# Respacing the ternary weight preparation: later transposes and copies, a split compare on VectorE, earlier q/k split, and a later g3 load

A Trainium2 kernel in raw Bass, reviewed for correctness before it was run.

## The reference

~~~python
import numpy as np
import jax
import jax.numpy as jnp
def _softmax(x, axis=-1):
    return jax.nn.softmax(x, axis=axis)
def _gelu(x):
    return jax.nn.gelu(x, approximate=True)
def _silu(x):
    return jax.nn.silu(x)
def _sigmoid(x):
    return jax.nn.sigmoid(x)
def _layernorm(x, axis=-1, eps=1e-05):
    m = jnp.mean(x, axis=axis, keepdims=True)
    v = jnp.var(x, axis=axis, keepdims=True)
    return (x - m) / jnp.sqrt(v + eps)
def _scatter_add(tgt, idx, src, axis=0):
    return tgt.at[idx].add(src)
def _segment_sum(src, seg, n):
    return jax.ops.segment_sum(src, seg, n)
kernel_name = 'mk_adaln_ffn_d1_seqx_r8_5de5d0'
def setup_inputs(seed: int=0):
    np.random.seed(seed)
    _w = jnp.asarray
    def _rec_inputs():
        import jax
        import jax.numpy as jnp
        _rk = jax.random.key(seed)
        x = 7.22e-05 + 1 * jax.random.normal(jax.random.fold_in(_rk, 1), (32, 32, 256), jnp.float32)
        _lenS = 32 - jax.random.randint(jax.random.fold_in(_rk, 7), (32,), 0, max(1, 32 // 4) + 1, jnp.int32)
        _lenS2 = 32 - jax.random.randint(jax.random.fold_in(_rk, 8), (32,), 0, max(1, 32 // 4) + 1, jnp.int32)
        cond_2048 = 0.0061147 + 1.02565 * jax.random.normal(jax.random.fold_in(_rk, 11), (32, 256), jnp.float32)
        return (x, cond_2048)
    x, cond_2048 = _rec_inputs()
    def _L0_cond_setup():
        import jax, jax.numpy as jnp
        import numpy as np
        DIM = 256
        H = 16
        DH = 128
        INNER = H * DH
        MLP = 4 * DIM
        B, T = (2, 256)
        EPS = 1e-06
        def _ln(x):
            mu = jnp.mean(x, axis=-1, keepdims=True)
            var = jnp.var(x, axis=-1, keepdims=True)
            return (x - mu) * jax.lax.rsqrt(var + EPS)
        key = jax.random.key(seed)
        ks = jax.random.split(key, 12)
        s = 0.02
        return {'x': jax.random.normal(ks[0], (B, T, DIM), jnp.float32), 'timestep_embed': jax.random.normal(ks[1], (B, DIM), jnp.float32), 'ada_w': jax.random.normal(ks[2], (DIM, 6 * DIM), jnp.float32) * s, 'ada_b': jnp.zeros((6 * DIM,), jnp.float32), 'qkv_w': jax.random.normal(ks[3], (DIM, 3 * INNER), jnp.float32) * s, 'qkv_b': jnp.zeros((3 * INNER,), jnp.float32), 'out_w': jax.random.normal(ks[4], (INNER, DIM), jnp.float32) * s, 'out_b': jnp.zeros((DIM,), jnp.float32), 'ffn_w1': jax.random.normal(ks[5], (DIM, MLP), jnp.float32) * s, 'ffn_b1': jnp.zeros((MLP,), jnp.float32), 'ffn_w2': jax.random.normal(ks[6], (MLP, DIM), jnp.float32) * s, 'ffn_b2': jnp.zeros((DIM,), jnp.float32)}
    _L0_cond_all = _L0_cond_setup()
    _L0_cond_in = {k: v for k, v in _L0_cond_all.items() if k in ('ada_w', 'ada_b', 'qkv_w', 'qkv_b', 'out_w', 'out_b', 'ffn_w1', 'ffn_b1', 'ffn_w2', 'ffn_b2')}
    del _L0_cond_all
    def _L0_ffn_setup():
        import jax, jax.numpy as jnp
        import numpy as np
        EPS = 1e-08
        def _rmsnorm(x, g):
            return g * (x * jax.lax.rsqrt(jnp.mean(x * x, axis=-1, keepdims=True) + EPS))
        def _act_quant(x):
            scale = 127.0 / jnp.clip(jnp.max(jnp.abs(x), axis=-1, keepdims=True), 0.0001, None)
            y = jnp.clip(jnp.round(x * scale), -128, 127) / scale
            return x + jax.lax.stop_gradient(y - x)
        def _ternary_quant(w):
            s = jnp.mean(jnp.abs(w))
            wq = jnp.round(jnp.tanh(w / (s + EPS))) * jnp.arctanh(s)
            return w + jax.lax.stop_gradient(wq - w)
        def _linear_bit(x, w, g):
            xq = _act_quant(_rmsnorm(x, g))
            wq = _ternary_quant(w)
            return jnp.einsum('bsd,od->bso', xq, wq)
        key = jax.random.key(seed)
        k = jax.random.split(key, 4)
        B, S, D, H = (4, 256, 256, 1024)
        std_up = float(np.sqrt(2.0 / (D + H)))
        std_dn = float(np.sqrt(2.0 / (H + D)))
        return {'x': jax.random.normal(k[0], (B, S, D), dtype=jnp.float32), 'w1': jax.random.normal(k[1], (H, D), dtype=jnp.float32) * std_up, 'g1': jnp.ones((D,), dtype=jnp.float32), 'w2': jax.random.normal(k[2], (H, D), dtype=jnp.float32) * std_up, 'g2': jnp.ones((D,), dtype=jnp.float32), 'w3': jax.random.normal(k[3], (D, H), dtype=jnp.float32) * std_dn, 'g3': jnp.ones((H,), dtype=jnp.float32)}
    _L0_ffn_all = _L0_ffn_setup()
    _L0_ffn_in = {k: v for k, v in _L0_ffn_all.items() if k in ('w1', 'g1', 'w2', 'g2', 'w3', 'g3')}
    del _L0_ffn_all
    return {'x': x, 'cond_2048': cond_2048, 'L0_cond_ada_w': _L0_cond_in['ada_w'], 'L0_cond_ada_b': _L0_cond_in['ada_b'], 'L0_cond_qkv_w': _L0_cond_in['qkv_w'], 'L0_cond_qkv_b': _L0_cond_in['qkv_b'], 'L0_cond_out_w': _L0_cond_in['out_w'], 'L0_cond_out_b': _L0_cond_in['out_b'], 'L0_cond_ffn_w1': _L0_cond_in['ffn_w1'], 'L0_cond_ffn_b1': _L0_cond_in['ffn_b1'], 'L0_cond_ffn_w2': _L0_cond_in['ffn_w2'], 'L0_cond_ffn_b2': _L0_cond_in['ffn_b2'], 'L0_ffn_w1': _L0_ffn_in['w1'], 'L0_ffn_g1': _L0_ffn_in['g1'], 'L0_ffn_w2': _L0_ffn_in['w2'], 'L0_ffn_g2': _L0_ffn_in['g2'], 'L0_ffn_w3': _L0_ffn_in['w3'], 'L0_ffn_g3': _L0_ffn_in['g3']}
def reference(x, cond_2048, L0_cond_ada_w, L0_cond_ada_b, L0_cond_qkv_w, L0_cond_qkv_b, L0_cond_out_w, L0_cond_out_b, L0_cond_ffn_w1, L0_cond_ffn_b1, L0_cond_ffn_w2, L0_cond_ffn_b2, L0_ffn_w1, L0_ffn_g1, L0_ffn_w2, L0_ffn_g2, L0_ffn_w3, L0_ffn_g3):
    import jax
    import jax.numpy as jnp
    def _L0_cond_ref(x, timestep_embed, ada_w, ada_b, qkv_w, qkv_b, out_w, out_b, ffn_w1, ffn_b1, ffn_w2, ffn_b2):
        import jax, jax.numpy as jnp
        import numpy as np
        DIM = 256
        H = 16
        DH = 128
        INNER = H * DH
        MLP = 4 * DIM
        B, T = (2, 256)
        EPS = 1e-06
        def _ln(x):
            mu = jnp.mean(x, axis=-1, keepdims=True)
            var = jnp.var(x, axis=-1, keepdims=True)
            return (x - mu) * jax.lax.rsqrt(var + EPS)
        Bc, Tc, D = x.shape
        ada = (timestep_embed @ ada_w + ada_b)[:, None, :]
        shift1, scale1, gate1, shift2, scale2, gate2 = jnp.split(ada, 6, axis=-1)
        x1 = _ln(x) * (1.0 + scale1) + shift1
        qkv = (x1 @ qkv_w + qkv_b).reshape(Bc, Tc, 3, H, DH)
        q, k, v = (qkv[:, :, 0], qkv[:, :, 1], qkv[:, :, 2])
        scale = DH ** (-0.5)
        attn = jnp.einsum('bthd,bshd->bhts', q, k) * scale
        attn = jax.nn.softmax(attn, axis=-1)
        attn_out = jnp.einsum('bhts,bshd->bthd', attn, v).reshape(Bc, Tc, INNER)
        attn_out = attn_out @ out_w + out_b
        x = x + gate1 * attn_out
        x2 = _ln(x) * (1.0 + scale2) + shift2
        h = jax.nn.gelu(x2 @ ffn_w1 + ffn_b1, approximate=False)
        x = x + gate2 * (h @ ffn_w2 + ffn_b2)
        return x
    def _L0_ffn_ref(x, w1, g1, w2, g2, w3, g3):
        import jax, jax.numpy as jnp
        import numpy as np
        EPS = 1e-08
        def _rmsnorm(x, g):
            return g * (x * jax.lax.rsqrt(jnp.mean(x * x, axis=-1, keepdims=True) + EPS))
        def _act_quant(x):
            scale = 127.0 / jnp.clip(jnp.max(jnp.abs(x), axis=-1, keepdims=True), 0.0001, None)
            y = jnp.clip(jnp.round(x * scale), -128, 127) / scale
            return x + jax.lax.stop_gradient(y - x)
        def _ternary_quant(w):
            s = jnp.mean(jnp.abs(w))
            wq = jnp.round(jnp.tanh(w / (s + EPS))) * jnp.arctanh(s)
            return w + jax.lax.stop_gradient(wq - w)
        def _linear_bit(x, w, g):
            xq = _act_quant(_rmsnorm(x, g))
            wq = _ternary_quant(w)
            return jnp.einsum('bsd,od->bso', xq, wq)
        swish = jax.nn.silu(_linear_bit(x, w1, g1))
        x_v = _linear_bit(x, w2, g2)
        h = swish * x_v
        return _linear_bit(h, w3, g3)
    x = x + _L0_ffn_ref(_L0_cond_ref(x, cond_2048, L0_cond_ada_w, L0_cond_ada_b, L0_cond_qkv_w, L0_cond_qkv_b, L0_cond_out_w, L0_cond_out_b, L0_cond_ffn_w1, L0_cond_ffn_b1, L0_cond_ffn_w2, L0_cond_ffn_b2), L0_ffn_w1, L0_ffn_g1, L0_ffn_w2, L0_ffn_g2, L0_ffn_w3, L0_ffn_g3)
    return x
_drawn_inputs = setup_inputs
def setup_inputs(seed=0):
    import zlib
    import numpy as np
    out = dict(_drawn_inputs(seed))
    spreads = {'L0_cond_ada_b': (0.0, 0.1),
     'L0_cond_qkv_b': (0.0, 0.1),
     'L0_cond_out_b': (0.0, 0.1),
     'L0_cond_ffn_b1': (0.0, 0.31),
     'L0_cond_ffn_b2': (0.0, 0.1),
     'L0_ffn_g1': (1.0, 0.2),
     'L0_ffn_g2': (1.0, 0.2),
     'L0_ffn_g3': (1.0, 0.2)}
    factors = {}
    for name, (base, spread) in spreads.items():
        noise = np.random.default_rng([zlib.crc32(name.encode()), seed]).standard_normal(out[name].shape)
        drawn = base * np.exp(spread * noise) if base else spread * noise
        out[name] = jnp.asarray(drawn.astype(out[name].dtype))
    for name, factor in factors.items():
        out[name] = (out[name] * factor).astype(out[name].dtype)
    return out
~~~

## The kernel before

This version passed the check below.

Parts that the change does not touch are left out, as marked.

~~~python
from contextlib import ExitStack
import concourse.bass as bass
from concourse import mybir
F32 = mybir.dt.float32
F32R = mybir.dt.float32r
BF16 = mybir.dt.bfloat16
F16 = mybir.dt.float16
FP8 = mybir.dt.float8e4
ALU = mybir.AluOpType
ACT = mybir.ActivationFunctionType
AX = mybir.AxisListType
P = 128
LN_EPS = 1e-6
RMS_EPS = 1e-8
QUANT_FLOOR = 1e-4
QUANT_CAP = 127.0 / QUANT_FLOOR
ROWS = 1.5 * 2.0 ** 10
ROUND = 1.5 * 2.0 ** 23 + 0x6600
ATANH_HALF = 0.5493061443340549
TERN_ORDER = (2, 0, 1)
SIZE = {F32: 4, F32R: 4, BF16: 2, F16: 2, FP8: 1}
class Count:
    def __init__(self, sem):
        self.sem, self.n = sem, 0
    def up(self, instruction):
        instruction.then_inc(self.sem, 1)
        self.n += 1
        return self.n
ROW = 1024
STEP = 64
# ... lines 31 to 46 left out
def adaln_bitffn(nc, x, cond, ada_w, ada_b, qkv_w, qkv_b, out_w, out_b, ffn_w1, ffn_b1, ffn_w2, ffn_b2,
                 w1, g1, w2, g2, w3, g3, out):
    NB, TB, D = x.shape
    T = NB * TB
    NT = T // P
    KD = D // P
    INNER = out_w.shape[0]
    DH = P
    H = INNER // DH
    HG = 4
    NG = H // HG
    GC = HG * DH
    MLP = ffn_w1.shape[1]
    MT = MLP // P
    BPT = P // TB
    SM_SCALE = float(DH) ** -0.5
    QT = 2 * P
    NQ = T // QT
    QB = QT // TB
    NPROJ = HG + 2
    ADA_COPIES = 4
    HALVES = 2
    HW = GC // HALVES
    MC = MLP // 2
    HALF = 2 * NQ
    NU = 2 * HALF
    assert NG == 4 and NQ == 4 and KD == 2
    TERN_UNITS = (3, 5, 6)
    V_LAST = range(2, HALF)
    def group(u):
        return 2 * (u // HALF) + u % 2
    def quarter(u):
        return u % HALF // 2
    x_d = x.rearrange("b t d -> (b t) d").rearrange("(n p) d -> p n d", p=P)
    out_d = out.rearrange("b t d -> (b t) d").rearrange("(n p) d -> p n d", p=P)
    adaw_d = ada_w.rearrange("(k p) c -> p k c", p=P)
    qkvw_d = qkv_w.rearrange("(k p) c -> p k c", p=P)
    wo_d = out_w.rearrange("(g h d e) c -> g h e d c", g=NG, h=HG, d=HG)
    ffn1_d = ffn_w1.rearrange("(k p) c -> p k c", p=P)
    ffn2_d = ffn_w2.rearrange("(m p) c -> p m c", p=P)
    tern_d = [w1.rearrange("(n p) d -> p n d", p=P), w2.rearrange("(n p) d -> p n d", p=P),
              w3.rearrange("(n p) h -> p n h", p=P)]
    gate_rows_d = nc.dram_tensor("gate_rows_scratch", (NB, 2 * D), F32, kind="Internal").ap()
    gate_tiles_d = gate_rows_d.rearrange("(t j) c -> j t c", j=BPT)
    def row(ap1d, n=P):
        return ap1d.rearrange("(a c) -> a c", a=1).broadcast_to([n, ap1d.shape[0]])
    with ExitStack() as ctx:
        floor = Floor(nc)
        sb, at = floor.new, floor.at
        def sem(name):
            return ctx.enter_context(nc.semaphore(name))
# ... lines 98 to 111 left out
        CH = 2 * KD * HW
        VW = KD * GC
        SLOT = HALVES * CH
        WO = SLOT + VW
# ... lines 116 to 139 left out
        NBIAS = 6 * KD + 3 * H + MT
# ... lines 141 to 217 left out
        proj_banks, att_banks, wide_banks = [ctx.enter_context(nc.psum_tensor(name, [P, 2, 512], F32))
                                             for name in ("proj_banks", "att_banks", "wide_banks")]
        proj_bank, att_bank, wide_bank = [[pair[:, i, :] for i in range(2)] for pair in (proj_banks, att_banks, wide_banks)]
        out_bank, turn_bank = [ctx.enter_context(nc.psum_tensor(name, [P, 512], F32)) for name in ("out_bank", "turn_bank")]
# ... lines 222 to 237 left out
        END_Z = [(b, t, c) for b in (NQ - 2, NQ - 1) for t in range(2) for c in range(2)]
# ... lines 239 to 383 left out
        def _(sp):
# ... lines 385 to 396 left out
            def load_bv(g):
                c0 = 2 * INNER + g * GC
                sp.dma_start(bv_row[:, g % 2, :], row(qkv_b[c0:c0 + GC])).then_inc(bv_in[g % 2], 16)
            def qk_split(g, c):
                sp.wait_ge(qk_hi, HALVES * g + c + 1)
                sp.wait_ge(qk_lo, HALVES * g + c + 1)
            def v_split(g):
                sp.wait_ge(vw_hi, g + 1)
# ... lines 405 to 431 left out
            for g in range(4):
                sp.dma_start(ada_bias[g * NB:(g + 1) * NB, :], row(ada_b[(2 + g) * D:(3 + g) * D], NB)).then_inc(
                    gate_bias_in, 16)
            for i in range(2, NQ):
                load_x(i, x_in[i])
            load_bv(1)
            for dst, src in ((out_b_row[:, :], out_b), (b2_row[:, :], ffn_b2), (g12_row[:, 0, :], g1),
                             (g12_row[:, 1, :], g2)):
                sp.dma_start(dst, row(src)).then_inc(rows_in, 16)
            wo_split(0)
            load_wo(1)
            for c in range(HALVES):
                qk_split(1, c)
            sp.dma_start(tern_stage[2], tern_d[2]).then_inc(tern_in[2], 16)
            sp.wait_ge(rows_mm, 1)
            sp.dma_start(tern_stage[0], tern_d[0]).then_inc(tern_in[0], 16)
            sp.wait_ge(rows_made, 1)
            for i, g in enumerate((0, 3)):
# ... lines 450 to 452 left out
            load_gate(gate1, 0, 0, gate1_in)
            sp.dma_start(tern_stage[1], tern_d[1]).then_inc(tern_in[1], 16)
            v_split(1)
            wo_split(1)
            sp.dma_start(f1_stage, ffn1_d).then_inc(f1_in, 16)
            sp.wait_ge(tern_ready, 1)
            for c in range(HALVES):
                load_qk(2, c)
            sp.wait_ge(gate1_read, 1)
# ... lines 462 to 465 left out
            sp.wait_ge(gate1_read, 2)
            load_gate(gate1, 0, 2, gate1_in)
            sp.wait_ge(x_turned, NQ)
            load_gate(gate2, 1, 0, gate2_in)
            sp.wait_ge(v_kept, 2 * (HALF - 1))
            load_bv(2)
            for c in range(HALVES):
                qk_split(2, c)
                load_qk(3, c)
            sp.wait_ge(gate1_read, 3)
            load_gate(gate1, 0, 3, gate1_in)
            v_split(2)
            load_v(3)
            sp.wait_ge(tern_ready, 2)
            sp.dma_start(f2_stage, ffn2_d).then_inc(f2_in, 16)
            sp.wait_ge(tern_turned, 2 * len(TERN_ORDER))
            sp.dma_start(g3_row[:, :], row(g3)).then_inc(g3_in, 16)
            sp.wait_ge(v_kept, 2 * HALF)
            load_bv(3)
            wo_split(2)
            load_wo(3)
            sp.wait_ge(gate1_read, 4)
            load_gate(gate1, 0, 0, gate1_in)
            def store(b):
                for t in range(2):
                    if b == NQ - 3:
                        sp.wait_ge(mid_ready, 1)
                    else:
                        sp.wait_ge(out_ready, 2 * (b if b < NQ - 3 else b - 1) + t + 1)
                    sp.dma_start(out_d[:, 2 * b + t:2 * b + t + 1, :], xin[:, 2 * b + t:2 * b + t + 1, :]).then_inc(
                        out_sent, 16)
            for b in range(NQ):
                if 1 <= b < NQ - 1:
                    sp.wait_ge(ffn2_read, b)
                    load_gate(gate2, 1, b, gate2_in)
                sp.wait_ge(res_done, b + 1)
                load_x(b, x_again[b])
                if b < NQ - 1:
                    load_gate(gate1, 0, b + 1, gate1_in)
# ... lines 505 to 512 left out
        def _(pe):
            def three_pass(dst, pairs, start=True, stop=True, late=None, each=None):
                hi = [(a, c) for a, b, c, d in pairs]
                left_lo = [(b, c) for a, b, c, d in pairs]
# ... lines 517 to 525 left out
                return mm
            def qk_unit(u, h, late=None):
                g, Q, c, r = group(u), quarter(u), h // (HG // HALVES), h % (HG // HALVES)
                hi, lo = w_hi[g % 2], w_lo[g % 2]
                if r == (1 if u == 1 and c == 0 else 0):
                    pe.wait_ge(qk_hi, HALVES * g + c + 1)
                    if late is None:
                        late = ("lhsT", (qk_lo, HALVES * g + c + 1))
                    else:
                        pe.wait_ge(qk_lo, HALVES * g + c + 1)
                if h >= 2:
                    pe.wait_ge(qk_kept, 2 * HG * u + (4 if u == 1 else 2 * (h - 1)))
# ... lines 538 to 563 left out
            def first_qk_unit(u):
                Q = quarter(u)
                pe.wait_ge(x1_hi_made, Q + 1)
                qk_unit(u, 0, ("rhs", (x1_lo_made, Q + 1)))
            def v_unit(u, t):
# ... lines 569 to 573 left out
                else:
                    pe.wait_ge(qk_kept, 2 * HG * (u + 1) - (0 if u in V_LAST else 2 - 2 * t))
                tok = slice(t * P, (t + 1) * P)
                cols = [slice(SLOT + k * GC, SLOT + (k + 1) * GC) for k in range(KD)]
                three_pass(v_bank(u, t),
                           [(x1_hi[:, Q, k, tok], x1_lo[:, Q, k, tok], w_hi[g % 2][:, cols[k]], w_lo[g % 2][:, cols[k]])
                            for k in range(KD)], late=("rhs", (vw_lo, g + 1)) if t == 0 else None).then_inc(projected, 1)
            def score(u):
                pe.wait_ge(qk_kept, 2 * HG * (u + 1))
                if u not in V_LAST:
                    pe.wait_ge(v_kept, 2 * u + 1)
                for t in range(2):
                    for h in range(HG):
                        cols = slice((t * HG + h) * TB, (t * HG + h + 1) * TB)
                        for j in range(BPT):
                            tok = slice(t * P + j * TB, t * P + (j + 1) * TB)
                            mm = pe.matmul(packed(u)[j * TB:(j + 1) * TB, cols], q_t[:, h, tok], k_t[:, h, tok],
                                           start=True, stop=True)
                mm.then_inc(scored, 1)
            def attend(u):
                pe.wait_ge(v_kept, 2 * u + 2)
                pe.wait_ge(probs_turned, u + 1)
                if u > 0:
                    pe.wait_ge(at_lo_made, 2 * u)
                if u == 1:
                    pe.wait_ge(rows_made, 1)
                    pe.wait_ge(ada_made, 4)
                elif u in TERN_UNITS:
                    pe.wait_ge(tern_kept, 2 * TERN_UNITS.index(u) + 2)
                elif u == NU - 1:
                    pe.wait_ge(shifted, NU)
                    pe.wait_ge(v_kept, 2 * NU)
                elif u > HALF:
                    a = (u - HALF) // 2 - 2
                    if u % 2 == 0 and a >= 0:
                        pe.wait_ge(h_ready, 4 * a + 4)
                    elif u % 2 == 1 and u > HALF + 1:
                        pe.wait_ge(gelu_done, MT * ((u - HALF) // 2))
                        if a >= 0:
                            pe.wait_ge(out_ready, 2 * a + 2)
                for t in range(2):
                    for h in range(HG):
                        for j in range(BPT):
                            r = slice(j * TB, (j + 1) * TB)
# ... lines 618 to 621 left out
            def out_proj(u, t):
# ... lines 623 to 631 left out
                three_pass(out_bank[:, t * D:(t + 1) * D],
                           [(at_hi[:, t, d, :], at_lo[:, t, d, :], wo_hi[g % 2][:, d, :], wo_lo[g % 2][:, d, :])
                            for d in range(HG)], start=(j == 0 and t == 0), stop=(j == 1 and t == 1),
                           late=("lhsT", (at_lo_made, 2 * u + 2)) if t == 0 else None).then_inc(out_mm, 1)
            def ada_cols(dst, first, loaded, columns, copies=1, last=True):
                n = copies * NB
# ... lines 638 to 647 left out
            def condition_rows():
                pe.wait_ge(ada2_in, 16)
                pe.wait_ge(at_lo_made, 2)
                for k in range(KD):
                    for g in range(4):
# ... lines 653 to 672 left out
                mm.then_inc(x_turned, 1)
            def tern_total(p):
                i = TERN_ORDER[p]
                pe.wait_ge(abs_ready, p + 1)
                if p < 2:
                    pe.wait_ge(x1_lo_made, p + 3)
                else:
                    pe.wait_ge(abs_read, p)
                pe.matmul(turn_bank[:, i:i + 1], ones[:, :], abs_sum[:, i:i + 1], start=True, stop=True).then_inc(abs_total, 1)
            def tern_turn(p):
                pe.wait_ge(tern_ready, p + 1)
                if p == 0:
                    pe.wait_ge(ident_h_made, 1)
                else:
                    pe.wait_ge(tern_kept, 2 * p)
                pe.wait_ge(at_lo_made, 2 * TERN_UNITS[p])
                for b in range(2):
                    dst = wide_bank[b][:, :].bitcast(F16)
                    for m in range(MT):
                        c0 = b * MLP + m * P if TERN_ORDER[p] == 2 else m * D + b * P
                        mm = pe.transpose(dst[:, m * P:(m + 1) * P], tern[p % 2][:, c0:c0 + P], ident_h[:, :])
                    mm.then_inc(tern_turned, 1)
            def x2_turn(b):
                pe.wait_ge(xn2_ready, 2 * b + 2)
                if b >= 1:
                    pe.wait_ge(q_kept, 2 * b)
                for k in range(KD):
                    for j in range(2):
                        mm = pe.transpose(turn_bank[:, k * QT + j * P:k * QT + (j + 1) * P],
                                          xn2[:, j, k * P:(k + 1) * P], ident[:, :])
                mm.then_inc(x2_turned, 1)
            def end_x2_turn(b, t):
                pe.wait_ge(xn2_ready, 2 * b + t + 1)
                pe.wait_ge(at_lo_made, 2 * NU)
                for k in range(KD):
                    mm = pe.transpose(att_bank[t][:, k * P:(k + 1) * P], xn2[:, t, k * P:(k + 1) * P], ident[:, :])
# ... lines 709 to 728 left out
            def ffn2(b, t):
# ... lines 730 to 737 left out
                three_pass(turn_bank[:, t * D:(t + 1) * D],
                           [(h_hi[:, m, tok], h_lo[:, m, tok], f2_hi[:, m, :], f2_lo[:, m, :])
                            for m in range(MT)],
                           late=("lhsT", *lows) if t == 0 else None,
                           each=(h_hi_made, (MT // 2) * b) if t == 0 else None).then_inc(ffn2_mm, 1)
            def late_ffn2(b, t, j):
                if j == 0 and t == 0:
                    pe.wait_ge(at_lo_made, 2 * NU)
                pe.wait_ge(h_hi_made, (MT // 2) * b + j + 1)
                low = (h_lo_made, (MT // 2) * b + j + 1) if j < 2 else (h_lo_dve, j - 1)
# ... lines 748 to 769 left out
            def q_turn(b, t, bank=turn_bank, xg=xg, alone=False, free=False):
# ... lines 771 to 787 left out
                mm.then_inc(q_turned, 1)
            def z_product(b, t, c, banks=wide_bank, held=None):
                if c == 0:
                    pe.wait_ge(q_kept, 2 * b + t + 1)
# ... lines 792 to 812 left out
            def hq_turn(b, t, rows, bank=turn_bank):
# ... lines 814 to 819 left out
                else:
                    pe.wait_ge(at_lo_made, 2 * (HALF + 2 * b + 5))
                for m in range(MT):
                    mm = pe.transpose(bank[:, :].bitcast(F16)[:, m * P:(m + 1) * P], rounded(rows[:, m * P:(m + 1) * P]),
# ... lines 824 to 856 left out
            opening_qk()
            for u in range(HALF):
                if u > 0 and u % 2 == 0:
                    first_qk_unit(u)
                elif u > 1:
                    qk_unit(u, 0)
                if u > 0:
                    qk_unit(u, 1)
                if u == 1:
                    qk_unit(u, 0)
                if u == 2:
                    x_turn(2)
                    rows_turn()
                if u == 1:
                    attend(0)
                if u - 1 in TERN_UNITS:
                    tern_turn(TERN_UNITS.index(u - 1))
                if u > 2:
                    for t in range(2):
                        out_proj(u - 2, t)
                qk_unit(u, 2)
                qk_unit(u, HG - 1)
                if u in V_LAST:
                    attend(u - 1)
                    score(u)
                    if u in (2, 4, 5):
                        tern_total((2, 4, 5).index(u))
                    elif u == 3:
                        x_turn(3)
                v_unit(u, 0)
                v_unit(u, 1)
                if u not in V_LAST:
                    score(u)
                if u == 0:
                    x_turn(1)
                elif u == 1:
                    for t in range(2):
                        out_proj(0, t)
                    condition_rows()
            for q in range(NQ):
# ... lines 897 to 912 left out
                if a >= 0:
                    pe.wait_ge(at_lo_made, 2 * u)
                    z_product(a, 0, 0)
                out_proj(u - 1, 1)
# ... lines 917 to 919 left out
                u = u + 1
                qk_unit(u, 0)
                if a >= 0:
                    z_product(a, 1, 0)
                qk_unit(u, 1)
                if a >= 0:
                    z_product(a, 1, 1)
                qk_unit(u, 2)
                qk_unit(u, 3)
                if b >= 0:
                    x2_turn(b)
                attend(u - 1)
                v_unit(u, 0)
                v_unit(u, 1)
                score(u)
                out_proj(u - 1, 0)
                if u < NU - 1:
                    if b >= 0:
                        pe.wait_ge(at_lo_made, 2 * u)
                        ffn1(b, range(MT // 2))
                    out_proj(u - 1, 1)
                    if b >= 0:
                        ffn1(b, [MT // 2])
                    if a >= 0:
                        hq_turn(a, 0, h_tiles[0])
                    if b >= 0:
                        ffn1(b, range(MT // 2 + 1, MT))
                    if a >= 0:
                        last_of_pair(a, b, 0)
                        hq_turn(a, 1, h_tiles[1], att_bank[0])
                    if q == 1:
# ... lines 951 to 958 left out
            out_proj(NU - 2, 1)
            pe.wait_ge(at_lo_made, 2 * (NU - 1))
            ffn1(a, range(0, 3))
            attend(NU - 1)
# ... lines 963 to 1052 left out
        def _(dve):
# ... lines 1054 to 1111 left out
            def late_conditions():
                src = wide_bank[0][:, 0:KD * P].rearrange("p (k g b) -> p k g b", k=KD, g=4)
                dve.wait_ge(rows_turned, 1)
                dve.tensor_scalar(ada_t[:, 3 * KD:4 * KD, :], src[:, :, 2, :], 1.0, None, ALU.add).then_inc(ada_made, 1)
                dve.tensor_copy(ada_t[:, 2 * KD:3 * KD, :], src[:, :, 1, :]).then_inc(ada_made, 1)
            def low_qk(c):
# ... lines 1118 to 1120 left out
            def opening_x():
# ... lines 1122 to 1134 left out
                low_qk(1)
            def split_qk(g, c):
                s = slice(c * CH, (c + 1) * CH)
                dve.wait_ge(qkw_in[c], 32 * (g + 1))
                if g >= 2:
                    dve.wait_ge(projected, NPROJ * (g + 4) + 2 * (c + 1))
                dve.tensor_copy(w_hi[g % 2][:, s], stage[:, s]).then_inc(qk_hi, 1)
            def split_v(g):
                dve.wait_ge(vw_in, 16 * (g + 1))
                if g >= 2:
                    dve.wait_ge(projected, NPROJ * (g + 5))
                dve.tensor_copy(w_hi[g % 2][:, SLOT:], stage[:, SLOT:WO]).then_inc(vw_hi, 1)
            def tern_thresholds(p):
                i = TERN_ORDER[p]
                mean = abs_mean[:, i:i + 1]
                dve.wait_ge(abs_total, p + 1)
                dve.tensor_scalar(mean, turn_bank[:, i:i + 1], 1.0 / (MLP * D), None, ALU.mult).then_inc(abs_read, 1)
                dve.wait_ge(abs_read, p + 1)
                for j, sign in enumerate((ATANH_HALF, -ATANH_HALF)):
                    n = own.up(dve.tensor_scalar(thr[:, i, j:j + 1], mean, RMS_EPS, sign, ALU.add, ALU.mult))
                return n
            def tern_make(p, n):
                i, dst = TERN_ORDER[p], tern[p % 2]
                after(n)
                if p >= 2:
                    dve.wait_ge(tern_turned, 2 * (p - 1))
                n = own.up(dve.tensor_scalar(dst, tern_stage[i], thr[:, i, 1:2], None, ALU.is_lt))
                after(n)
                dve.scalar_tensor_tensor(dst, tern_stage[i], thr[:, i, 0:1], dst, ALU.is_gt,
                                         ALU.subtract).then_inc(tern_ready, 1)
            def tern_ratio():
                n = own.up(dve.tensor_scalar(ratio[:, :, 0], abs_mean[:, :], -1.0, 1.0, ALU.mult, ALU.add))
                after(n)
                n = own.up(dve.reciprocal(ratio[:, :, 1], ratio[:, :, 0]))
                after(n)
                n = own.up(dve.tensor_scalar(ratio[:, :, 0], abs_mean[:, :], 1.0, None, ALU.add))
                after(n)
                dve.tensor_tensor(ratio[:, :, 0], ratio[:, :, 0], ratio[:, :, 1], ALU.mult).then_inc(ratio_ready, 1)
            def keep_v(u, t):
                dve.wait_ge(projected, NPROJ * u + HG + t + 1)
                dve.wait_ge(bv_in[u % 2], 16 * (1 + u // HALF))
                if u > 0:
                    dve.wait_ge(attended, 2 * u - 1 + t)
# ... lines 1178 to 1207 left out
            def at_low(u, p):
                dve.wait_ge(at_hi_made, 2 * u + p + 1)
                dve.tensor_tensor(att_to(at_lo, p), att_from(u, p), att_to(at_hi, p).bitcast(F32),
                                  ALU.subtract).then_inc(at_lo_made, 1)
            def attention_tail(u):
                at_turn(u - 1, 0)
# ... lines 1214 to 1224 left out
            def residual_gate(b, xa=xa):
                dve.wait_ge(gate1_in, 16 * BPT * (NQ + b + 1))
                dve.wait_ge(out_mm, 2 * (HALF + 2 * b + 2))
                if xa is not late_xa:
                    dve.wait_ge(acc_done, NQ)
# ... lines 1230 to 1420 left out
            opening_x()
            for u in range(HALF):
                if u == 0:
                    x_stats(1)
                    x_norm(1)
                    for t in range(2):
                        keep_v(0, t)
                    softmax_shift(0)
                else:
                    softmax_norm(u - 1)
                if u == 1:
                    x1_make(1)
                elif u in (2, 4):
                    if u == 2:
                        late_conditions()
                    x1_make(u // 2 + 1)
                elif u == 3:
                    x_norm(3)
                    tern_make(0, tern_thresholds(0))
                elif u == 5:
                    tern_make(1, tern_thresholds(1))
                elif u == 6:
                    tern_make(2, n)
                elif u == 7:
                    tern_ratio()
                    split_v(2)
                    split_qk(3, 0)
                if u > 0:
                    attention_tail(u)
                if u == 5:
                    n = tern_thresholds(2)
                elif u == 7:
                    split_qk(3, 1)
                elif u == 6:
                    for c in range(HALVES):
                        split_qk(2, c)
                if u == 1:
                    for i in range(2, NQ):
                        x_stats(i)
                    x_norm(2)
                    condition_bias()
            dve.wait_ge(rows_in, 16 * 4)
            softmax_norm(HALF - 1)
            for q in range(NQ):
                u, b, a = HALF + 2 * q, q - 1, q - 2
                if a >= 0:
                    ffn_residual(a)
                    dve.wait_ge(g_scaled, 2)
                    weighed = [quantise_weigh(a, t) for t in range(2)]
                for p in range(2):
                    at_turn(u - 1, p)
                if a >= 0:
                    ffn_after(weighed[0])
                    quantise_round(a, 0, quantise_amax(0))
                    ffn_after(weighed[1])
                if a == 0:
                    keep_v(u, 0)
                    for p in range(2):
                        at_low(u - 1, p)
                    softmax_shift(u)
                    quantise_deq(a, 0)
                    quantise_round(a, 1, quantise_amax(1))
                elif a == 1:
                    maxima = quantise_amax(1)
                    at_low(u - 1, 0)
                    keep_v(u, 0)
                    at_low(u - 1, 1)
                    quantise_round(a, 1, maxima)
                    softmax_shift(u)
                    quantise_deq(a, 0)
                else:
                    if q == 0:
                        split_v(3)
                    keep_v(u, 0)
                    for p in range(2):
                        at_low(u - 1, p)
                if a >= 0:
                    quantise_deq(a, 1)
                    hidden(a, 0, 0)
                keep_v(u, 1)
                if a < 0:
                    softmax_shift(u)
                if b >= 0:
                    residual_gate(b)
                if a >= 0:
                    hidden(a, 0, 1)
                if b >= 0:
                    residual_add(b)
                    residual_stats(b)
                if a >= 0:
                    softmax_sum(u)
                    hidden(a, 1, 0)
                u = u + 1
                if b >= 0:
                    x2_norm(b)
                if a < 0:
                    softmax_sum(u - 1)
                softmax_scale(u - 1)
# ... lines 1519 to 1632 left out
            dve.tensor_scalar(late_hqt[1][:, MT // 2:, :], end_half_bank[1][1][:, 0:D].bitcast(F16).rearrange(
                "p (m t) -> p m t", m=MT // 2), -ROWS, None, ALU.add).then_inc(half_kept_dve, 1)
            for i, src in enumerate((*end_last_bank[0], *end_last_bank[1])):
                dve.wait_ge(last_mm, 2 * a + i + 1)
                output(a + i // 2, i % 2, src[:, 0:D])
        @block.scalar
        def _(act):
# ... lines 1640 to 1675 left out
            def tern_abs(p):
                i = TERN_ORDER[p]
                act.wait_ge(tern_in[i], 16)
                if p >= 1:
                    act.wait_ge(abs_ready, p)
                act.activation(abs_dump[:, :], tern_stage[i], ACT.Abs, accum_out=abs_sum[:, i:i + 1]).then_inc(abs_ready, 1)
            def tern_keep(p, b):
                i = TERN_ORDER[p]
                act.wait_ge(tern_turned, 2 * p + b + 1)
                src = wide_bank[b][:, :].bitcast(F16)
                if i < 2:
                    act.copy(w12t[:, i, b, :], src, saturate=False).then_inc(tern_kept, 1)
                else:
                    act.copy(w3t[:, :, b * P:(b + 1) * P], src.rearrange("p (m c) -> p m c", m=MT),
                             saturate=False).then_inc(tern_kept, 1)
            def high_f1():
                act.wait_ge(f1_in, 16)
# ... lines 1693 to 1695 left out
            def high_f2():
                act.wait_ge(f2_in, 16)
                act.wait_ge(tern_turned, 4)
                for j in range(2):
                    m = slice(j * MT // 2, (j + 1) * MT // 2)
# ... lines 1701 to 1717 left out
            def h_high(b, j):
# ... lines 1719 to 1721 left out
                act.copy(h_hi[:, 2 * j:2 * j + 2, :], hf(2 * j, 2)).then_inc(h_hi_made, 1)
            def square(b, t, xa=xa, others=None):
                act.wait_ge(xc_ready, b + 1)
                if 2 * b + t > 0:
# ... lines 1726 to 1737 left out
            def scale_rows():
                act.wait_ge(rows_in, 16 * 4)
                act.activation(g12_row[:, :, :], g12_row[:, :, :], ACT.Copy, scale=QUANT_CAP).then_inc(g_scaled, 1)
                act.wait_ge(g3_in, 16)
                act.activation(g3_row[:, :], g3_row[:, :], ACT.Copy, scale=QUANT_CAP).then_inc(g_scaled, 1)
            def keep_q(b, t, bank=turn_bank):
                act.wait_ge(q_turned, 2 * b + t + 1)
# ... lines 1745 to 1754 left out
            def end_silu(i):
# ... lines 1756 to 1761 left out
                act.activation(late_swish[:, i % 4, :], end_z_banks[i][0][:, :], ACT.Silu,
                               scale=deq[:, b % 2, t, 0:1]).then_inc(silu_done, 1)
            def square_hidden(b, t, h=None, others=None):
                act.wait_ge(h_ready, 4 * b + 2 * t + 2)
                act.wait_ge(sq_ready, others or 2 * b + 2)
# ... lines 1767 to 1775 left out
            act.wait_ge(ident_made, 2)
            load_table(ACT.Exp)
            act.wait_ge(turned0, 1)
            act.copy(cond_t[:, :, :].rearrange("p k b -> p (k b)"), proj_bank[0][:, 0:KD * NB]).then_inc(cols_made, 1)
            act.wait_ge(turned0, 2)
            act.copy(bias_cols[:, :], att_bank[0][:, 0:NBIAS]).then_inc(cols_made, 1)
            high_qk(0, 0)
            act.wait_ge(x1_ready, 1)
            act.copy(x1_hi[:, 0], x2).then_inc(x1_hi_made, 1)
            high_qk(0, 1)
            act.wait_ge(cols_made, 2)
            for u in range(HALF):
                if u == 1:
                    exponent(0)
                for h in ((1, 0, 2, 3) if u == 1 else range(HG)):
                    if h == 2 and u - 1 in TERN_UNITS:
                        for b in range(2):
                            tern_keep(TERN_UNITS.index(u - 1), b)
                    if h == 2 and u > 2 and u % 2 == 1:
                        acc_keep(u // 2 - 1)
                    keep_qk(u, h)
                    if h == 0 and u < 2:
                        high_v(u)
                        if u == 1:
                            high_wo(0)
                    elif u == 2 and h == 1:
                        tern_abs(0)
                if u > 0:
                    at_high(u - 1, 0)
                    if u in V_LAST:
                        exponent(u)
                    at_high(u - 1, 1)
                if u == 0:
                    for c in range(HALVES):
                        high_qk(1, c)
                if u == 1:
                    exponent(1)
                    high_wo(1)
                elif u == 2:
                    tern_abs(1)
                elif u == 3:
                    tern_abs(2)
                elif u == 4:
                    high_f1()
                elif u == 7:
                    act.wait_ge(ratio_ready, 1)
                    act.activation(alpha[:, :], ratio[:, :, 0], ACT.Ln).then_inc(ln_done, 1)
                    act.wait_ge(ln_done, 1)
                    act.activation(alpha_q[:, :], alpha[:, :], ACT.Copy, scale=0.5 / 127.0 / QUANT_CAP).then_inc(ln_done, 1)
                    load_table(ACT.Exp)
            for q in range(NQ):
                u, b, a = HALF + 2 * q, q - 1, q - 2
                if a >= 0:
                    load_table(ACT.Exp)
                for h in range(HG):
                    keep_qk(u, h)
                    if a >= 0 and h == 0:
                        for t in range(2):
                            square(a, t)
                    elif h >= 2:
                        at_high(u - 1, h - 2)
                if q == 0:
                    high_wo(2)
                if a >= 0:
                    keep_q(a, 0)
                exponent(u)
                if a >= 0:
                    load_table(ACT.Silu)
                    silu(a, 0, 0)
                    keep_q(a, 1)
                    silu(a, 0, 1)
# ... lines 1847 to 1953 left out
        def _(pool):
# ... lines 1955 to 1967 left out
            def low_half(g, c):
                s = slice(c * CH, (c + 1) * CH)
                pool.wait_ge(qk_hi, HALVES * g + c + 1)
                pool.tensor_tensor(w_lo[g % 2][:, s], stage[:, s], w_hi[g % 2][:, s].bitcast(F32),
                                   ALU.subtract).then_inc(qk_lo, 1)
# ... lines 1973 to 2002 left out
            def x2_rstd(b):
                pool.wait_ge(var2_ready, 2 * b + 2)
                pool.tensor_scalar(var_eps2[:, :], mv2[:, :, 1], LN_EPS, None, ALU.add).then_inc(eps_added, 1)
                pool.wait_ge(eps_added, NQ + b + 1)
                inv_sqrt(rstd2[:, :], var_eps2[:, :], rstd2_ready)
# ... lines 2008 to 2043 left out
            def hidden_weigh(b, t):
                pool.wait_ge(g_scaled, 2)
                pool.wait_ge(hsq_ready, 2 * b + t + 1)
                pool.tensor_tensor(h_tiles[t], h_tiles[t], g3_row[:, :], ALU.mult).then_inc(g_weighed, 1)
            x_rstd(0)
            pool.wait_ge(qk_lo, HALVES)
            low_v(0)
            x_rstd(1)
# ... lines 2052 to 2087 left out
            def end_weigh(i, dst, h):
                q, t, c = END_Z[i]
                cols = slice(c * MC, (c + 1) * MC)
                pool.wait_ge(h_ready, 4 * (NQ - 2) + i + 1)
                pool.tensor_tensor(dst[:, cols], h[:, cols], g3_row[:, cols], ALU.mult).then_inc(h_weighted, 1)
            x2_rstd(b)
            pool.wait_ge(rows_weighed, 1)
# ... lines 2095 to 2115 left out
_INS = ["x", "cond_2048", "L0_cond_ada_w", "L0_cond_ada_b", "L0_cond_qkv_w", "L0_cond_qkv_b", "L0_cond_out_w",
        "L0_cond_out_b", "L0_cond_ffn_w1", "L0_cond_ffn_b1", "L0_cond_ffn_w2", "L0_cond_ffn_b2", "L0_ffn_w1",
        "L0_ffn_g1", "L0_ffn_w2", "L0_ffn_g2", "L0_ffn_w3", "L0_ffn_g3"]
_OUT = ((32, 32, 256), "float32")
def kernel(**inputs):
# ... lines 2121 to 2125 left out
    for name in _INS:
        a = np.ascontiguousarray(inputs[name])
        arrays[f"in_{name}"] = a
        args.append(nc.dram_tensor(f"in_{name}", a.shape, mybir.dt.from_np(a.dtype), kind="ExternalInput").ap())
    shape, dtype = _OUT
    args.append(nc.dram_tensor("out_0", shape, mybir.dt.from_np(np.dtype(dtype)), kind="ExternalOutput").ap())
# ... lines 2132 to 2135 left out
~~~

## The change

The change spreads the ternarisation of the three FFN weight matrices over more attention units, so that no unit carries a whole threshold, compare, transpose and copy chain. The two VectorE compares of each matrix become `tern_below` and `tern_make`, issued in different units. The TensorE transposes move to units 5, 7 and 9, with ScalarE copying each pair out of `wide_bank` before the next `attend` takes the banks. The group-2 q/k split starts one step earlier, and the `g3_row` load moves behind the last transpose that still reads the space it takes.

~~~diff
--- before.py
+++ after.py
@@ -70,9 +70,9 @@
     MC = MLP // 2
     HALF = 2 * NQ
     NU = 2 * HALF
     assert NG == 4 and NQ == 4 and KD == 2
-    TERN_UNITS = (3, 5, 6)
+    TERN_UNITS = (5, 7, HALF + 1)
     V_LAST = range(2, HALF)
     def group(u):
         return 2 * (u // HALF) + u % 2
     def quarter(u):
@@ -477,16 +477,16 @@
             v_split(2)
             load_v(3)
             sp.wait_ge(tern_ready, 2)
             sp.dma_start(f2_stage, ffn2_d).then_inc(f2_in, 16)
-            sp.wait_ge(tern_turned, 2 * len(TERN_ORDER))
-            sp.dma_start(g3_row[:, :], row(g3)).then_inc(g3_in, 16)
             sp.wait_ge(v_kept, 2 * HALF)
             load_bv(3)
             wo_split(2)
             load_wo(3)
             sp.wait_ge(gate1_read, 4)
             load_gate(gate1, 0, 0, gate1_in)
+            sp.wait_ge(tern_turned, 2 * len(TERN_ORDER))
+            sp.dma_start(g3_row[:, :], row(g3)).then_inc(g3_in, 16)
             def store(b):
                 for t in range(2):
                     if b == NQ - 3:
                         sp.wait_ge(mid_ready, 1)
@@ -597,10 +597,12 @@
                     pe.wait_ge(at_lo_made, 2 * u)
                 if u == 1:
                     pe.wait_ge(rows_made, 1)
                     pe.wait_ge(ada_made, 4)
-                elif u in TERN_UNITS:
-                    pe.wait_ge(tern_kept, 2 * TERN_UNITS.index(u) + 2)
+                elif u + 1 in TERN_UNITS[:2]:
+                    pe.wait_ge(tern_kept, 2 * TERN_UNITS.index(u + 1) + 2)
+                elif u == TERN_UNITS[2]:
+                    pe.wait_ge(tern_kept, 2 * len(TERN_UNITS))
                 elif u == NU - 1:
                     pe.wait_ge(shifted, NU)
                     pe.wait_ge(v_kept, 2 * NU)
                 elif u > HALF:
@@ -684,9 +686,9 @@
                 if p == 0:
                     pe.wait_ge(ident_h_made, 1)
                 else:
                     pe.wait_ge(tern_kept, 2 * p)
-                pe.wait_ge(at_lo_made, 2 * TERN_UNITS[p])
+                pe.wait_ge(at_lo_made, 2 * TERN_UNITS[p] - (2 if TERN_UNITS[p] in V_LAST else 0))
                 for b in range(2):
                     dst = wide_bank[b][:, :].bitcast(F16)
                     for m in range(MT):
                         c0 = b * MLP + m * P if TERN_ORDER[p] == 2 else m * D + b * P
@@ -868,10 +870,10 @@
                     x_turn(2)
                     rows_turn()
                 if u == 1:
                     attend(0)
-                if u - 1 in TERN_UNITS:
-                    tern_turn(TERN_UNITS.index(u - 1))
+                if u in TERN_UNITS:
+                    tern_turn(TERN_UNITS.index(u))
                 if u > 2:
                     for t in range(2):
                         out_proj(u - 2, t)
                 qk_unit(u, 2)
@@ -931,8 +933,10 @@
                 attend(u - 1)
                 v_unit(u, 0)
                 v_unit(u, 1)
                 score(u)
+                if u in TERN_UNITS:
+                    tern_turn(TERN_UNITS.index(u))
                 out_proj(u - 1, 0)
                 if u < NU - 1:
                     if b >= 0:
                         pe.wait_ge(at_lo_made, 2 * u)
@@ -1152,14 +1156,16 @@
                 dve.wait_ge(abs_read, p + 1)
                 for j, sign in enumerate((ATANH_HALF, -ATANH_HALF)):
                     n = own.up(dve.tensor_scalar(thr[:, i, j:j + 1], mean, RMS_EPS, sign, ALU.add, ALU.mult))
                 return n
-            def tern_make(p, n):
+            def tern_below(p, n):
                 i, dst = TERN_ORDER[p], tern[p % 2]
                 after(n)
                 if p >= 2:
                     dve.wait_ge(tern_turned, 2 * (p - 1))
-                n = own.up(dve.tensor_scalar(dst, tern_stage[i], thr[:, i, 1:2], None, ALU.is_lt))
+                return own.up(dve.tensor_scalar(dst, tern_stage[i], thr[:, i, 1:2], None, ALU.is_lt))
+            def tern_make(p, n):
+                i, dst = TERN_ORDER[p], tern[p % 2]
                 after(n)
                 dve.scalar_tensor_tensor(dst, tern_stage[i], thr[:, i, 0:1], dst, ALU.is_gt,
                                          ALU.subtract).then_inc(tern_ready, 1)
             def tern_ratio():
@@ -1432,16 +1438,19 @@
                     x1_make(1)
                 elif u in (2, 4):
                     if u == 2:
                         late_conditions()
+                    else:
+                        tern_make(0, below)
                     x1_make(u // 2 + 1)
                 elif u == 3:
                     x_norm(3)
-                    tern_make(0, tern_thresholds(0))
+                    below = tern_below(0, tern_thresholds(0))
                 elif u == 5:
-                    tern_make(1, tern_thresholds(1))
+                    below = tern_below(1, tern_thresholds(1))
                 elif u == 6:
-                    tern_make(2, n)
+                    tern_make(1, below)
+                    split_qk(2, 0)
                 elif u == 7:
                     tern_ratio()
                     split_v(2)
                     split_qk(3, 0)
@@ -1451,17 +1460,17 @@
                     n = tern_thresholds(2)
                 elif u == 7:
                     split_qk(3, 1)
                 elif u == 6:
-                    for c in range(HALVES):
-                        split_qk(2, c)
+                    split_qk(2, 1)
                 if u == 1:
                     for i in range(2, NQ):
                         x_stats(i)
                     x_norm(2)
                     condition_bias()
             dve.wait_ge(rows_in, 16 * 4)
             softmax_norm(HALF - 1)
+            below = tern_below(2, n)
             for q in range(NQ):
                 u, b, a = HALF + 2 * q, q - 1, q - 2
                 if a >= 0:
                     ffn_residual(a)
@@ -1499,8 +1508,10 @@
                     hidden(a, 0, 0)
                 keep_v(u, 1)
                 if a < 0:
                     softmax_shift(u)
+                if q == 0:
+                    tern_make(2, below)
                 if b >= 0:
                     residual_gate(b)
                 if a >= 0:
                     hidden(a, 0, 1)
@@ -1787,11 +1798,11 @@
             for u in range(HALF):
                 if u == 1:
                     exponent(0)
                 for h in ((1, 0, 2, 3) if u == 1 else range(HG)):
-                    if h == 2 and u - 1 in TERN_UNITS:
+                    if h == 2 and u in TERN_UNITS:
                         for b in range(2):
-                            tern_keep(TERN_UNITS.index(u - 1), b)
+                            tern_keep(TERN_UNITS.index(u), b)
                     if h == 2 and u > 2 and u % 2 == 1:
                         acc_keep(u // 2 - 1)
                     keep_qk(u, h)
                     if h == 0 and u < 2:
@@ -1827,8 +1838,10 @@
                 u, b, a = HALF + 2 * q, q - 1, q - 2
                 if a >= 0:
                     load_table(ACT.Exp)
                 for h in range(HG):
+                    if u - 1 in TERN_UNITS and h < 2:
+                        tern_keep(TERN_UNITS.index(u - 1), h)
                     keep_qk(u, h)
                     if a >= 0 and h == 0:
                         for t in range(2):
                             square(a, t)
~~~

## The check

The check is the build for the chip, then a run in the instruction-level simulator with its race detector on. The run must end, and the outputs must be finite and agree with the reference within bounds. The ways it can end:

A. it passes
B. a data race: two accesses to the same memory (SBUF, PSUM or DRAM) that nothing orders, a PSUM bank conflict among them
C. a semaphore race: a wait that different increments can meet, or an increment or clear that is not ordered with a wait and can change what the wait sees
D. deadlock or hang: instructions wait on each other for ever, whether the build finds the cycle, the simulator stops, or the run times out
E. NaN or inf turns up in an output or on the way
F. wrong values: finite, but they differ from the reference by more than the check allows
G. a read of memory that was never written or still holds another tile's data, or an access out of bounds
H. the build refuses the kernel: no space, an operand or instruction that the hardware rules do not allow, or a check of the builder such as low-precision accumulation
I. the chip stops the program with an error

## The review, before the run

**Schedule.** `TERN_UNITS` becomes (5, 7, 9). TensorE calls `tern_turn(0)` at u=5, `tern_turn(1)` at u=7, and `tern_turn(2)` after `score(9)` in trip q=0.

**`wide_bank` before each turn.** Turn 0 waits for `at_lo_made` 2·5−2 = 8, so units 0..3 are read, and the last writer is `attend(3)`. Turn 1 waits for 12 after `attend(5)`. Turn 2 waits for 18 after `attend(8)`. All three are right.

**`wide_bank` after each turn.** `attend(4)` waits for `tern_kept` 2, `attend(6)` for 4 and `attend(9)` for 6. These are right only if `tern_keep` runs exactly once per (p, b), six increments in all.

**ScalarE's `tern_keep` calls, the least trusted place.**
- In the first loop, `if h == 2 and u in TERN_UNITS` fires at u=5 (p=0) and u=7 (p=1). `tern_kept` is then 4.
- In the q loop, u is 8, 10, 12, 14, and the test is `if u - 1 in TERN_UNITS and h < 2`.
- At u=10, u−1 = 9 gives p=2, as intended.
- At u=8, u−1 = 7 is also a member, so `tern_keep(1, 0)` and `tern_keep(1, 1)` run a second time.

**What the second copy reads.** Its wait, `act.wait_ge(tern_turned, 2 * p + b + 1)`, needs 3 and 4, long since reached. By then `attend(6)` has overwritten `wide_bank`, released by the first copies' `tern_kept` 4. ScalarE has also passed `at_high(6, 1)`, so the banks hold unit 6's fp32 attention output.

`act.copy(w12t[:, i, b, :], src, saturate=False)` with i=0 replaces the good ternary w1 by those words viewed as fp16. The high halves look like ordinary numbers. The low halves are mantissa bits, and about one in 32 has an all-ones fp16 exponent, which is NaN or inf. With 256 contraction rows, almost every w1 column of `z_product` made from low halves receives one.

**Does a race come first?**
- If `attend(7)` follows `qk_unit(8, 3)`, as in the visible second half of the trip, the overwrite comes behind that unit. That waits for `qk_kept` 64+4, which needs `keep_qk(8, 1)`, issued after both stray copies. The read is then ordered before the overwrite.
- The stray increments bring `tern_kept` to 6 early, so `attend(9)` no longer really waits for p=2. If `attend(9)` follows `qk_unit(10, 3)` in the same way, it is still behind a wait for `keep_qk(10, 1)`, which follows `tern_keep(2, 1)`.
- The repeated write of `w12t` is ordered by `tern_kept` 4, `attend(6)` and the attention turn. All `tern_kept` increments come from one engine.

**VectorE.** `tern_below` returns its `own` count and `tern_make` waits on it. `below` is consumed before each reassignment, and `n` from unit 5 survives to `tern_below(2, n)`. That call waits for `tern_turned` 2 before it reuses `tern[0]`. Safe.

**Early `split_qk(2, 0)`.** It waits for `projected` 36+2 = 38, which is units 0..5 plus heads 0 and 1 of unit 6. TensorE can reach that without the rest of VectorE's unit 6, since `keep_v(5, ·)` is already done. No cycle.

**Staging.** `load_qk(2, c)` still waits for `tern_ready` 1 and `f2_stage` for `tern_ready` 2. The `g3_row` load still waits for `tern_turned` 6. It now depends on unit 9, so a `scale_rows` placed early in ScalarE's q=0 trip would hang. That call site is not shown, but `g_scaled` 2 is first needed by VectorE at q=2.

**Remaining doubt.** `tern_stage[1]` now lives until `tern_make(2)` in q=0, and the allocation map is not shown.

Shapes, dtypes and instruction forms are unchanged.

Chances: A 4, B 16, C 2, D 9, E 57, F 9, G 2, H 1, I 0.

Forecast: E

## The result

The version failed with a data race.

~~~text
PsumBankConflict: PSUM bank conflict (core 0): Activation READ(wide_banks) and the earlier DVE READ(wide_banks) both use PSUM bank 4, partitions 0-31, and nothing orders them: the earlier instruction is DVE instruction #161 and engine Activation is only synchronized with DVE instructions through #157. Two engines may not access one 2048-byte PSUM bank within the same 32-partition quadrant at the same time, reads included and whether or not their bytes overlap (here partitions 0-127 on DVE and 0-127 on Activation): the bank is one single-ported RAM per partition and the hardware does not arbitrate. On trn2 the NEFF runs to completion and NRT reports TRAINIUM_NC_ERROR_TYPE_PSUM_COLLISION (NRT_EXEC_COMPLETED_WITH_ERR, code 1004), a colliding read can return corrupted data and a colliding Activation or DVE write is mostly dropped; measured for every pairing of a PE write, an Activation read or write and a DVE read or write in one block, clean across quadrants and across banks. Order the two with a semaphore wait, or put them on different banks. (neuron-cc's scheduler fences such pairs, in a pass concourse does not run; Tile serializes the accesses to each PSUM bank.)
Prior Instruction I-4379 : DVE TensorTensor wait:S[at_hi_made]>=14 out=[dt.float32r@at_lo_73_set+64:[[1024, 128], [32, 2], [128, 8], [1, 32]]] in=[dt.float32@wide_banks_set+256:[[1024, 128], [512, 2], [1, 256]], dt.float32@at_hi_72_set+64:[[1024, 128], [32, 2], [128, 8], [1, 32]]] op=AluOpType.subtract  update:S[at_lo_made]++1
Current Instruction I-5250 : ACT TensorCopy wait:S[tern_turned]>=3 out=[dt.float8e4@w12t_87_set:[[4096, 128], [1, 1024]]] in=[dt.float16@wide_banks_set:[[2048, 128], [1, 1024]]]  update:S[tern_kept]++1
~~~

## The repair

A later version passed the same check. Against the failing version:

~~~diff
--- before.py
+++ after.py
@@ -1833,20 +1833,20 @@
                     act.activation(alpha[:, :], ratio[:, :, 0], ACT.Ln).then_inc(ln_done, 1)
                     act.wait_ge(ln_done, 1)
                     act.activation(alpha_q[:, :], alpha[:, :], ACT.Copy, scale=0.5 / 127.0 / QUANT_CAP).then_inc(ln_done, 1)
                     load_table(ACT.Exp)
             for q in range(NQ):
                 u, b, a = HALF + 2 * q, q - 1, q - 2
                 if a >= 0:
                     load_table(ACT.Exp)
                 for h in range(HG):
-                    if u - 1 in TERN_UNITS and h < 2:
-                        tern_keep(TERN_UNITS.index(u - 1), h)
+                    if u - 1 == TERN_UNITS[2] and h < 2:
+                        tern_keep(2, h)
                     keep_qk(u, h)
                     if a >= 0 and h == 0:
                         for t in range(2):
                             square(a, t)
                     elif h >= 2:
                         at_high(u - 1, h - 2)
                 if q == 0:
                     high_wo(2)
                 if a >= 0:
~~~

## Why

**The fault.** ScalarE's new line in the q loop is `if u - 1 in TERN_UNITS and h < 2:`, with `TERN_UNITS = (5, 7, HALF + 1)`, that is (5, 7, 9). In the q loop u takes 8, 10, 12 and 14, so u−1 takes 7, 9, 11 and 13. The value 9 is the one wanted, since the third transpose runs at unit 9. The value 7 is also a member, so `tern_keep(1, 0)` and `tern_keep(1, 1)` run a second time at u=8.

**Which copy the message names.** The ScalarE instruction waits for `tern_turned` 3. In `tern_keep` that is 2·p+b+1 with p=1, b=0, and its output is `w12t`, which fits TERN_ORDER[1] = 0. The VectorE instruction waits for `at_hi_made` 14, which in `at_low` is 2·u+p+1 with u=6, p=1.

The proper `tern_keep(1, 0)` at u=7 comes before `attend(6)`, because that `attend` waits for `tern_kept` 4. `at_low(6, 1)` uses the output of `attend(6)`, so it comes after the proper copy. A copy that finds `at_low(6, 1)` earlier and unordered must be the stray one at u=8.

**How the conflict arises.**
- Near the end of its u=7 pass ScalarE issues `at_high(6, 1)`, which is what lets `at_low(6, 1)` start.
- `at_low(6, 1)` on VectorE subtracts `at_hi` from the attention output. Its access pattern covers columns 256 to 511 of both `wide_banks`.
- ScalarE goes on to q=0 and issues the stray copy. Its only wait is for `tern_turned` 3, a count ScalarE had already waited for in unit 7, so it orders nothing new. By the checker's report, no wait in front of it covers `at_low(6, 1)`.
- Both instructions read bank 4 on partitions 0–127, and the checker found ScalarE synchronised with VectorE only through #157, short of #161.

The proper copies are safe by a chain. `tern_turn(p)` on TensorE waits for `at_lo_made`, which covers VectorE's last read, and ScalarE then waits for the new `tern_turned` count.

**The repair.** `if u - 1 == TERN_UNITS[2] and h < 2:` is true only at u=10, so the stray copies are gone. `tern_keep(2, h)` is the same call the old line made at u=10, since the index of 9 is 2. Every line of the repair belongs to this fault.

It is a cure, not a silencing. It also removes a second write of the finished ternary w1 from attention data viewed as fp16. It restores the `tern_kept` total from 8 to 6, so that `attend(9)`'s wait for 6 means the third matrix again. A wait for `at_lo_made` 14 before the stray copy would have ordered the two reads but left w1 overwritten (not run).

**Not settled.** The run stopped at the conflict, so what the overwritten `w12t` would have done to the output was not run. Which VectorE instruction is #157, and whether `at_low(6, 0)` was unordered as well, the message does not say.

## On a chip

Yes. The Trainium skill's page "PSUM — Partial Sum Buffer" reports that a ScalarE read overlapping a VectorE read of one bank and quadrant raises a collision error (status 1004) and mostly returns wrong data. Going by the code, the stray copy would also overwrite the finished ternary w1 even if the two reads never met in time.

## The review in hindsight

The review named the causing line and the stray trip exactly, but chose E. What went wrong for the reported pair is an omission. The sentence "ScalarE has also passed `at_high(6, 1)`, so the banks hold unit 6's fp32 attention output" is true, but the review did not go on to ask who else was reading those banks.

`at_high(6, 1)` is precisely what releases VectorE's `at_low(6, 1)`, through `dve.wait_ge(at_hi_made, 2 * u + p + 1)`. The review had itself used `at_lo_made` as the count that shows `wide_bank` has been read. The stray copy waits only for `tern_turned`, so nothing places it after that read.

The section "Does a race come first?" tested `attend(7)`'s overwrite, the `w12t` rewrite and the semaphore counts. It did not test ScalarE's read against VectorE's read of the same bank. Two reads suffice for a conflict in PSUM, and the checker reports it before a bad value can reach an output.

## What to carry to other kernels

When a membership test over a schedule list is copied into a second loop, evaluate it for every index of that loop: an entry served by the first loop can match again there. A repeated consumer whose wait is on a count that its own engine has already waited for gains no new ordering from that wait. For every PSUM read ask which other engine may be reading the same bank and quadrant, because on trn2 two such reads by different engines at the same time already collide.
